# A change to a kernel

A Trainium2 kernel in Tile. Each change is traced through the code before it is run; then its result is given, and at the end why.

## The inputs

From the reference program:

~~~python
kernel_name = 'mk_prb_d1_jaxref_r2_d10c29'
_drawn_inputs = setup_inputs
def setup_inputs(seed: int=0):
    np.random.seed(seed)
    _w = jnp.asarray
    def _L0_attn_setup():
        import jax, jax.numpy as jnp
        import numpy as np
        B, S, D, H = (4, 1024, 512, 16)
        HD = D // H
        key = jax.random.key(seed)
        ks = jax.random.split(key, 5)
        s = 1.0 / np.sqrt(D)
        return {'x': jax.random.normal(ks[0], (B, S, D), dtype=jnp.float32), 'W_attn': jax.random.normal(ks[1], (D, 3 * D), dtype=jnp.float32) * s, 'b_attn': jnp.zeros((3 * D,), dtype=jnp.float32), 'W_proj': jax.random.normal(ks[2], (D, D), dtype=jnp.float32) * s, 'b_proj': jnp.zeros((D,), dtype=jnp.float32)}
    _L0_attn_in = _L0_attn_setup()
    def _L0_ffn_setup():
        import jax, jax.numpy as jnp
        import numpy as np
        BLOCK = 16
        _GRID = jnp.array([0.0, 0.5, 1.0, 1.5, 2.0, 3.0, 4.0, 6.0], dtype=jnp.float32)
        _MID = jnp.array([0.25, 0.75, 1.25, 1.75, 2.5, 3.5, 5.0], dtype=jnp.float32)
        def fp4_quant_dequant(x):
            shape = x.shape
            xb = x.reshape(shape[:-1] + (shape[-1] // BLOCK, BLOCK))
            scale = jnp.max(jnp.abs(xb), axis=-1, keepdims=True) / 6.0
            scale = jnp.maximum(scale, jnp.float32(1e-12))
            xn = xb / scale
            idx = jnp.searchsorted(_MID, jnp.abs(xn))
            q = _GRID[idx] * jnp.sign(xn) * scale
            return q.reshape(shape)
        def fp4_linear(x, w):
            xq = fp4_quant_dequant(x)
            wq = fp4_quant_dequant(w)
            return jnp.einsum('bsk,nk->bsn', xq, wq)
        key = jax.random.key(seed)
        k1, k2, k3, k4 = jax.random.split(key, 4)
        H, I = (512, 1408)
        x = jax.random.normal(k1, (4, 2048, H), dtype=jnp.float32)
        w_gate = jax.random.normal(k2, (I, H), dtype=jnp.float32) * 0.02
        w_up = jax.random.normal(k3, (I, H), dtype=jnp.float32) * 0.02
        w_down = jax.random.normal(k4, (H, I), dtype=jnp.float32) * 0.02
        return {'x': x, 'w_gate': w_gate, 'w_up': w_up, 'w_down': w_down}
    _L0_ffn_in = _L0_ffn_setup()
    _d = {'L0_attn_x': _L0_attn_in['x'], 'L0_attn_W_attn': _L0_attn_in['W_attn'], 'L0_attn_b_attn': _L0_attn_in['b_attn'], 'L0_attn_W_proj': _L0_attn_in['W_proj'], 'L0_attn_b_proj': _L0_attn_in['b_proj'], 'L0_ffn_w_gate': _L0_ffn_in['w_gate'], 'L0_ffn_w_up': _L0_ffn_in['w_up'], 'L0_ffn_w_down': _L0_ffn_in['w_down']}
    _x0 = _d['L0_attn_x']
    _d['L0_attn_x'] = jax.random.normal(jax.random.fold_in(jax.random.key(seed), 1), (8, 1024, 512), dtype=_x0.dtype)
    del _x0
    return _d
def setup_inputs(seed=0):
    import zlib
    import numpy as np
    out = dict(_drawn_inputs(seed))
    spreads = {'L0_attn_b_attn': (0.0, 0.1), 'L0_attn_b_proj': (0.0, 0.1)}
    factors = {}
    for name, (base, spread) in spreads.items():
        noise = np.random.default_rng([zlib.crc32(name.encode()), seed]).standard_normal(out[name].shape)
        drawn = base * np.exp(spread * noise) if base else spread * noise
        out[name] = jnp.asarray(drawn.astype(out[name].dtype))
    for name, factor in factors.items():
        out[name] = (out[name] * factor).astype(out[name].dtype)
    return out
~~~

## The kernel

This version passes the check below. Parts that the changes do not touch are left out, as marked.

~~~python
import itertools
from contextlib import ExitStack
import concourse.bass as bass
import concourse.tile as tile
from concourse import mybir
from concourse.masks import make_causal_mask, make_identity
from concourse._compat import with_exitstack
F32 = mybir.dt.float32
F32R = mybir.dt.float32r
BF16 = mybir.dt.bfloat16
I32 = mybir.dt.int32
AF = mybir.ActivationFunctionType
ALU = mybir.AluOpType
AX = mybir.AxisListType
PSUM = bass.MemoryType.PSUM
DRAM = bass.MemoryType.DRAM
P = 128
HEADS = 16
BLOCK = 16
EPS = 1e-5
MASKED = -1e30
@with_exitstack
# ... lines 23 to 34 left out
):
    nc = tc.nc
    B, S, D = x.shape
    I = w_gate.shape[0]
    HD = D // HEADS
    NC = D // P
    NI = I // P
    NT = S // P
    QT = 2
    QW = QT * P
    HPC = P // HD
    HU = 2
    NU = HEADS // HU
    assert NU == NT
    QG = 4
    W = QG * P
    AHEAD = 2 * NT
    LAG = 2
    LAST = NT + 2
    SOONER = 0.3
    QUEUE = 2.0
    LATE = 0.6
    SURE = 0.4
    SPREAD = 1.4
    HOP = 0.2
    TABLE = 1.3
    AHEAD_OF_OTHERS = 0.6
    SCALE = HD**-0.5
    CW = 4 * P
    chunks = [(c, min(CW, I - c)) for c in range(0, I, CW)]
    const = ctx.enter_context(tc.tile_pool(name="const", bufs=1))
    p1 = ctx.enter_context(tc.tile_pool(name="p1", bufs=1))
    p2 = ctx.enter_context(tc.tile_pool(name="p2", bufs=2))
    p3 = ctx.enter_context(tc.tile_pool(name="p3", bufs=3))
    p4 = ctx.enter_context(tc.tile_pool(name="p4", bufs=4))
    p5 = ctx.enter_context(tc.tile_pool(name="p5", bufs=5))
    p6 = ctx.enter_context(tc.tile_pool(name="p6", bufs=6))
    p8 = ctx.enter_context(tc.tile_pool(name="p8", bufs=8))
    dram = ctx.enter_context(tc.tile_pool(name="dram", bufs=6, space=DRAM))
    ps_g = ctx.enter_context(tc.tile_pool(name="ps_g", bufs=1, space=PSUM))
    ps_a = ctx.enter_context(tc.tile_pool(name="ps_a", bufs=1, space=PSUM))
    ident = const.tile([P, P], F32, name="ident")
    make_identity(nc, ident)
    mask = const.tile([P, P], F32, name="mask")
    make_causal_mask(nc, mask, mask_val=MASKED)
    power = const.tile([P, 1], F32, name="power")
    nc.gpsimd.memset(power, -0.5)
    pick_f = p2.tile([P, HPC, P], F32, name="full")
    pick = const.tile([P, HPC, P], F32R, name="pick")
# ... lines 84 to 87 left out
    zeros = p2.tile([P, W], F32, name="high")
    nc.gpsimd.memset(zeros, 0.0)
    shifts = []
    for k in range(2):
        sh = const.tile([P, W], F32R, name=f"shT{k}")
        nc.vector.tensor_copy(sh, zeros)
        shifts.append(sh)
    bqk = const.tile([P, 2, NC], F32, name="bqk")
    bv = const.tile([P, NC], F32, name="bv")
    bp = const.tile([P, D], F32, name="bp")
    wgT = const.tile([P, NC, I], F32, name="wgT")
    wuT = const.tile([P, NC, I], F32, name="wuT")
    wdT = const.tile([P, NI, D], F32, name="wdT")
    wa_in = w_attn.rearrange("(c p) f -> p c f", p=P)
    wp_in = w_proj.rearrange("(c p) f -> p c f", p=P)
    clock = [0.0]
    free = {"act": 0.0, "dve": 0.0, "pool": 0.0}
    table = [None]
    waiting_list = []
    def on(engine, us, after=0.0):
        free[engine] = max(free[engine], clock[0], after + HOP) + us
        return free[engine]
    def act(columns, after=0.0, function="other"):
        if function == "other":
            function = table[0]
        switch = TABLE if function != table[0] else 0.0
        table[0] = function
        return on("act", 0.17 + 0.00083 * columns + switch, after)
    def dve(us, after=0.0):
        return on("dve", us, after)
    def pool(us, after=0.0):
        return on("pool", us, after)
    class Later:
        def __init__(self, us, action):
            self.due, self.action = clock[0] + us, action
            waiting_list.append(self)
        def now(self):
            if self.action is not None:
                action, self.action = self.action, None
                action()
    def passed(us):
        end = clock[0] + us
        while True:
            due = [e for e in waiting_list if e.due <= end]
            if not due:
                break
            first = min(due, key=lambda e: e.due)
            waiting_list.remove(first)
            clock[0] = max(clock[0], first.due)
            first.now()
        clock[0] = end
    class Banks:
        def __init__(self):
            self.tiles = [ps_g.tile([P, W], F32, name=f"bank{k}") for k in range(6)]
            self.at = [0.0] * 6
            self.held = set()
        def when(self, count):
            return sorted(self.at)[count - 1] if count else 0.0
        def take(self):
            while len(self.held) == len(self.tiles):
                passed(0.2)
            k = min((k for k in range(len(self.tiles)) if k not in self.held), key=self.at.__getitem__)
            self.at[k] = float("inf")
            self.held.add(k)
            return k, self.tiles[k]
        def expect(self, k, time):
            self.at[k] = time
        def back(self, k, time):
            self.at[k] = time
            self.held.remove(k)
    banks = Banks()
    class Ring:
        def __init__(self, pool, name, src, count=None):
            self.pool, self.name, self.src, self.count = pool, name, src, count
            self.cols = itertools.cycle(range(0, src.shape[2], 2 * P))
            self.loaded, self.later = [], []
        def load_in(self, us):
            self.later.append(Later(us, self.load))
        def load(self):
            if self.count is not None:
                self.count -= 1
                if self.count < 0:
                    return
            col = next(self.cols)
            w = self.pool.tile([P, NC, 2 * P], F32, name=self.name)
            nc.sync.dma_start(out=w, in_=self.src[:, :, col : col + 2 * P])
            self.loaded.append(w)
        def take(self):
            while not self.loaded:
                self.later.pop(0).now()
            return self.loaded.pop(0)
    ring_a = Ring(p2, "wa", wa_in, B * NT // QT * 3 * D // (2 * P))
    ring_p = Ring(p1, "wp", wp_in)
    def load_biases():
        nc.sync.dma_start(out=bv, in_=b_attn[2 * D : 3 * D].rearrange("(c p) -> p c", p=P))
        nc.sync.dma_start(out=bp, in_=b_proj.partition_broadcast(P))
        wide = p1.tile([P, NC, P], F32, name="inv_y")
        nc.vector.tensor_copy(wide, bv.unsqueeze(2).broadcast_to([P, NC, P]))
        for half in range(2):
            wp = ring_p.take()
            k, bank = banks.take()
            pb = bank[:, : 2 * P]
            for c in range(NC):
                nc.tensor.matmul(pb, lhsT=wide[:, c, :], rhs=wp[:, c, :], start=(c == 0), stop=(c == NC - 1))
            cols = slice(half * 2 * P, (half + 1) * 2 * P)
            nc.vector.tensor_tensor(bp[:, cols], pb, bp[:, cols], ALU.add)
            ring_p.load()
            passed(1.8)
            banks.back(k, dve(0.4))
    running = []
    class Quantised:
        def __init__(self, src, w, xs, after=0.0):
            while len(running) > 1:
                running[0].done()
            running.append(self)
            self.out, self.end = xs, 0.0
            self.left = []
            start = max(0.0, after - clock[0])
            for wide, us, engine, action in self.operations(src, w, xs):
                us = us + wide * w / CW
                self.left.append(Later(start, lambda us=us, engine=engine, action=action: self.one(us, engine, action)))
                start += SPREAD * us
            self.expected = clock[0] + start
        def one(self, us, engine, action):
            action()
            self.end = on(engine, us, self.end)
        def ready(self):
            return self.expected if any(e.action for e in self.left) else self.end
        def wait(self):
            while self.ready() > clock[0] + 0.05:
                yield 0.0, self.ready(), 1
        def done(self):
            for entry in self.left:
                entry.now()
            if self in running:
                running.remove(self)
            return self.out
        def operations(self, src, w, xs):
            nb = w // BLOCK
            blocks = lambda a: a.rearrange("p (n e) -> p n e", e=BLOCK)
            spread = lambda a: a.unsqueeze(2).broadcast_to([P, nb, BLOCK])
            scale = p4.tile([P, CW // BLOCK], F32, name="scale")[:, :nb]
            inv = p4.tile([P, CW // BLOCK], F32, name="inv")[:, :nb]
            step = p2.tile([P, CW], F32, name="step")[:, :w]
            def scales():
                nc.vector.tensor_scalar(scale, scale, 1.0 / 6.0, 1e-12, ALU.mult, ALU.max)
                nc.vector.reciprocal(inv, scale)
                nc.vector.tensor_scalar_mul(inv, inv, 1.0 - 2.0**-24)
            def powers():
                nc.vector.tensor_scalar(
                    step.bitcast(I32), xs.bitcast(I32), 0x7F800000, None, ALU.bitwise_and
                )
                nc.vector.tensor_scalar(step, step, 1.0, 1.5 * 2.0**22, ALU.max, ALU.mult)
            return [
# ... lines 242 to 252 left out
                (0.7, 0.0, "dve", lambda: nc.vector.tensor_tensor(xs, xs, step, ALU.add)),
                (0.7, 0.0, "dve", lambda: nc.vector.tensor_tensor(xs, xs, step, ALU.subtract)),
                (0.7, 0.0, "dve", lambda: nc.vector.tensor_tensor(blocks(xs), blocks(xs), spread(scale), ALU.mult)),
            ]
    def transposed(dst, src, n):
        k, bank = banks.take()
        for i in range(n):
            nc.tensor.transpose(bank[:, i * P : (i + 1) * P], src[:, i * P : (i + 1) * P], ident)
        nc.scalar.copy(dst, bank[:, : n * P].rearrange("p (n e) -> p n e", e=P))
        end = act(n * P, clock[0] + 0.11 * n)
        banks.back(k, end)
        return end
    def weights_quantised():
        pieces = []
        for src, dst in ((w_gate, wgT), (w_up, wuT), (w_down, wdT)):
            rows, cols = src.shape
            for r in range(0, rows, P):
                for c in range(0, cols, CW):
                    pieces.append((src, dst, r, c, min(CW, cols - c)))
        def load(src, dst, r, c, w):
            raw = p3.tile([P, CW], F32, name="hid")[:, :w]
            nc.sync.dma_start(out=raw, in_=src[r : r + P, c : c + w])
            return raw
        loaded = [load(*piece) for piece in pieces[:3]]
        done = []
        yield 0.0, clock[0] + 4.0, 0
        for k, piece in enumerate(pieces):
            raw = loaded.pop(0)
            done.append((piece, Quantised(raw, piece[4], raw)))
            while len(done) > (1 if k + 1 < len(pieces) else 0):
                (_, dst, r, c, w), wq = done.pop(0)
                yield from wq.wait()
                transposed(dst[:, c // P : (c + w) // P, r : r + P], wq.done(), w // P)
                if len(pieces) > k + 2:
                    loaded.append(load(*pieces[k + 2]))
                yield 0.11 * w / P, 0.0, 0, 0.5
    def load_tokens(tl):
        tl.xt = p2.tile([P, D], F32, name="xt")
        nc.sync.dma_start(out=tl.xt, in_=x[tl.b, tl.t * P : (tl.t + 1) * P, :])
    def normed(tl):
        xt = tl.xt
        stats = p4.tile([P, 6], F32, name="stats")
        mv = p4.tile([P, 2], F32, name="mv")
        rstd = p4.tile([P, 1], F32, name="rstd")
        nc.vector.bn_stats(stats, xt)
        nc.vector.bn_aggr(mv, stats)
        nc.vector.tensor_scalar_add(rstd, mv[:, 1:2], EPS)
        nc.gpsimd.tensor_tensor(rstd, rstd, power, ALU.pow)
        yield 0.0, pool(0.6, dve(1.1)), 0
        nc.vector.tensor_scalar(xt, xt, mv[:, 0:1], rstd, ALU.subtract, ALU.mult)
        tl.ready = dve(0.57)
        tl.xn = dram.tile([P, D], F32, name="xn_kept", bufs=AHEAD + LAG + 4)
        tl.kept = Later(tl.ready - clock[0] + 0.5, lambda: nc.sync.dma_start(out=tl.xn, in_=xt))
    def prepare(tl):
        i = tl.t % QT
        if i == 0:
            tl.batch.xnT = p1.tile([P, NC, QW], F32, name="xnT")
        yield 0.0, tl.ready, 1
        end = transposed(tl.batch.xnT[:, :, i * P : (i + 1) * P], tl.xt, NC)
        yield 0.45, 0.0, 0
        tl.kept.now()
        if tl.n + 2 < N:
            load_tokens(tiles[tl.n + 2])
        if tl.n + 1 < N:
            yield from normed(tiles[tl.n + 1])
        if i == QT - 1:
            yield from project(tl.batch, tl.t // QT, end)
    stored = []
    def settle(entries):
        while entries:
            entries.pop(0).now()
    def quantised(tl):
        tl.kept.now()
        xs = p1.tile([P, CW], F32, name="xs")
        nc.sync.dma_start(out=xs, in_=tl.xn)
        yield 0.0, clock[0] + 5.0, 0
        xq = Quantised(xs, D, xs)
        yield from xq.wait()
        xqT = p3.tile([P, NC, P], F32, name="xqT")
        tl.there = transposed(xqT, xq.done(), NC)
        tl.xqT = xqT
        yield 0.45, 0.0, 0
    def project(batch, g, after):
        xnT = batch.xnT
        yield 0.0, after, 1
        for s in range(2):
            for f in range(0, NC, 2):
                wa = ring_a.take()
                k, bank = banks.take()
                pq = bank.rearrange("p (j t) -> p j t", j=2)
                for j in range(2):
                    for c in range(NC):
                        nc.tensor.matmul(
                            pq[:, j, :],
                            lhsT=wa[:, c, j * P : (j + 1) * P],
                            rhs=xnT[:, c, :],
                            start=(c == 0),
                            stop=(c == NC - 1),
                        )
                ring_a.load_in(3.44 + HOP)
                settle(stored)
                full = p2.tile([P, 2, QW], F32, name="full")
                for j in range(2):
                    nc.scalar.activation(
                        full[:, j, :],
                        pq[:, j, :],
                        AF.Identity,
                        bias=bqk[:, s, f + j : f + j + 1],
                        scale=SCALE if s == 0 else 1.0,
                    )
                    end = act(QW, clock[0] + 1.7 * (j + 1))
                banks.back(k, end)
                high = p2.tile([P, 2, QW], F32R, name="high")
                low = full.bitcast(F32R)
                def split(full=full, high=high, low=low):
                    nc.vector.tensor_copy(high, full)
                    nc.vector.tensor_tensor(low, full, high.bitcast(F32), ALU.subtract)
                    dve(1.15)
                def store(s=s, f=f, high=high, low=low):
                    for piece, part in ((0, high), (1, low)):
                        nc.sync.dma_start(
                            out=batch.qk[s, piece, f : f + 2, :, g * QW : (g + 1) * QW].rearrange("f p t -> p f t"),
                            in_=part.bitcast(F32),
                        )
                stored.append(Later(end - clock[0] - 0.3, split))
                stored.append(Later(end - clock[0] + 2.0, store))
                yield 3.44, 0.0, 1
        for f in range(0, NC, 2):
            wa = ring_a.take()
            k, bank = banks.take()
            pv = bank.rearrange("p (i t) -> p i t", i=QT)
            for i in range(QT):
                for c in range(NC):
                    nc.tensor.matmul(
                        pv[:, i, :],
                        lhsT=xnT[:, c, i * P : (i + 1) * P],
                        rhs=wa[:, c, :],
                        start=(c == 0),
                        stop=(c == NC - 1),
                    )
            ring_a.load_in(3.44 + HOP)
            settle(stored)
            v_out = p2.tile([P, QT, 2 * P], F32, name="full")
            nc.scalar.copy(v_out, pv)
            end = act(W, clock[0] + 3.44)
            banks.back(k, end)
            def store(f=f, v_out=v_out):
                nc.sync.dma_start(
                    out=batch.v[g * QT : (g + 1) * QT, :, f * P : (f + 2) * P].rearrange("t p e -> p t e"), in_=v_out
                )
            stored.append(Later(end - clock[0] + 0.5, store))
            yield 3.44, 0.0, 1
    def load_half(un, h):
        f, r0 = un.u * HU // HPC, un.u * HU % HPC
        for name, pool, s, pieces, lst in (("qs", p5, 0, (0, 0, 1, 1), un.qs), ("ks", p6, 1, (0, 1, 0, 1), un.ks)):
            tl = pool.tile([P, HU, W], F32R, name=name)
            for g, piece in enumerate(pieces):
                nc.sync.dma_start(
                    out=tl.bitcast(F32)[g * HD : (g + 1) * HD],
                    in_=un.batch.qk[s, piece, f, r0 * HD : (r0 + HU) * HD, h * W : (h + 1) * W].rearrange(
                        "(r d) t -> d r t", d=HD
                    ),
                )
            lst.append(tl)
    def load_values(un):
        for h in range(2):
            v = p4.tile([P, QG, HU * HD], F32, name="vs")
            cols = slice(un.u * HU * HD, (un.u + 1) * HU * HD)
            nc.sync.dma_start(
                out=v, in_=un.batch.v[h * QG : (h + 1) * QG, :, cols].rearrange("t p e -> p t e")
            )
            un.vs.append(v)
    def maxima(un):
        NK = QG * HU
        neg = p2.tile([P, 3, NK], F32, name="neg")
        sums = p2.tile([P, 3, NK], F32, name="row_sums")
        older = []
        def summed(bank, sc, n, kind, k, count):
            for j in range(count):
                part = sc[:, j * n : (j + 1) * n]
                nc.scalar.activation(
                    part,
                    part,
                    AF.Exp,
                    bias=neg[:, kind, k + j : k + j + 1],
# ... lines 438 to 482 left out
        least = p2.tile([P, NK], F32, name="least")
        nc.vector.tensor_tensor(least, neg[:, 1, :], neg[:, 2, :], ALU.min)
        gap = p2.tile([P, 2, NK], F32, name="gap")
        for part in range(2):
# ... lines 487 to 492 left out
        high = p2.tile([P, 2, NK], F32R, name="neg_high")
        stat = p2.tile([P, 3, 2, HU, QG], F32, name="stat")
# ... lines 495 to 504 left out
        statT = p2.tile([rows, P], F32, name="statT")
        nc.scalar.copy(statT, pt[:rows, :P])
        end = act(P, clock[0] + 0.15)
        banks.back(bank, end)
        def store():
            un.shift = dram.tile([2, 2, HU, W], F32, name="shift_kept")
            nc.sync.dma_start(
                out=un.shift.rearrange("e q r (i p) -> (e q r i) p", p=P), in_=statT[: 2 * 2 * NK, :]
            )
            nc.sync.dma_start(
                out=un.batch.inverses[un.u].rearrange("q r (i p) -> (q r i) p", p=P), in_=statT[2 * 2 * NK :, :]
            )
            Later(3.0, load)
        def load():
            un.shT = shifts[un.n % 2]
            for q in range(2):
                for r in range(HU):
                    row = (q * HU + r) * HD
                    nc.sync.dma_start(out=un.shT.bitcast(F32)[row : row + 2, :], in_=un.shift[:, q, r, :])
            un.ready = clock[0] + 4.0
        Later(end - clock[0] + 0.5, store)
        yield 0.15, 0.0, 0
    def weigh(un):
# ... lines 528 to 532 left out
        def loads(Q):
            if un.n + 2 < N:
                load_half(units[un.n + 2], Q)
            if un.n + 1 < N and Q == 0:
                load_values(units[un.n + 1])
        yield 0.0, un.ready, 2
        for Q in range(2):
            Later(1.0, lambda Q=Q: loads(Q))
            y = ps_a.tile([P, W], F32, name="y")
            last = (Q + 1) * QG - 1
            waiting = []
            def weighted():
                for j, r, pr, q0 in waiting:
                    h, jj = j // QG, j % QG
                    row = (j % 2 * HU + r) * HD
# ... lines 548 to 555 left out
                    )
                return 0.3 + (W - min(q0 for _, _, _, q0 in waiting)) * 0.0017
            ready = 0.0
            for j in range(last + 1):
# ... lines 560 to 562 left out
                for r in range(HU):
# ... lines 564 to 574 left out
                    pr = p8.tile([P, W], F32, name="pr")
# ... lines 576 to 593 left out
                    fresh.append((j, r, pr, 0 if j < 2 else q0))
                if j % 2 == 0 and waiting:
                    yield 2 * cost, max(ready, emptied), 0
                    yield weighted(), 0.0, 2
# ... lines 598 to 604 left out
            yu = p1.tile([P, W], F32, name="yu")
            nc.scalar.copy(yu, y)
            emptied = act(W, clock[0] + cost)
            def store(Q=Q, yu=yu):
                rows = slice(r0 * HD, (r0 + HU) * HD)
                for part in range(2):
                    nc.sync.dma_start(
                        out=un.batch.y[part, f, rows, Q * W : (Q + 1) * W],
                        in_=yu[part * HU * HD : (part + 1) * HU * HD, :],
                    )
                un.batch.units_done += Q
            Later(emptied - clock[0] + 0.5, store)
            yield cost, 0.0, 2
    def network(tiles):
        emptied = [0.0]
        def turn(job):
            yield from job.hq.wait()
            job.hqT = p2.tile([P, CW // P, P], F32, name="hqT")
            job.turned = transposed(job.hqT[:, : job.w // P, :], job.hq.done(), job.w // P)
            yield 0.11 * job.w / P, 0.0, 0
        def down(job):
            tl = job.tl
            yield 0.0, max(job.turned, emptied[0] if job.i0 == 0 else 0.0), 0
            if job.i0 == 0:
                tl.acc = ps_a.tile([P, D], F32, name="acc")
                tl.xr = p3.tile([P, D], F32, name="res")
                nc.sync.dma_start(out=tl.xr, in_=x[tl.b, tl.t * P : (tl.t + 1) * P, :])
                def with_bias():
                    nc.gpsimd.tensor_tensor(tl.xr, tl.xr, bp, ALU.add)
                    pool(1.35)
                tl.biased = Later(6.0, with_bias)
            for j in range(job.w // P):
# ... lines 637 to 640 left out
                if i == NI - 1:
# ... lines 642 to 645 left out
                    tl.part = dram.tile([P, D], F32, name="part_kept", bufs=NT + 10)
# ... lines 647 to 651 left out
        def product(job, wT):
# ... lines 653 to 657 left out
            for c in range(NC):
                nc.tensor.matmul(
# ... lines 660 to 662 left out
                    start=(c == 0),
                    stop=(c == NC - 1),
                )
                if c == 1:
                    yield 1.72 * job.w / CW, 0.0, 0
        def gated(job):
            job.hid = p3.tile([P, CW], F32, name="hid")[:, : job.w]
            nc.scalar.activation(job.hid, job.g, AF.Silu)
            job.gated = act(job.w, clock[0] + 1.72 * job.w / CW, "silu")
            banks.back(job.bank, job.gated)
        def hidden(job):
            nc.vector.tensor_tensor(job.hid, job.hid, job.g, ALU.mult)
            end = dve(0.7, max(job.gated, clock[0] + 1.72 * job.w / CW))
            banks.back(job.bank, end)
            job.hq = Quantised(job.hid, job.w, job.hid, end)
        def jobs():
            for tl in tiles:
                for i0, w in chunks:
                    yield Job(tl, i0, w)
        stream = jobs()
        older = []
        while True:
            pair = [job for job in (next(stream, None), next(stream, None)) if job is not None]
            if not pair and not older:
                return
            for job in pair:
                yield from product(job, wgT)
                if job is pair[-1]:
                    for each in pair:
                        gated(each)
                yield 1.72 * job.w / CW, 0.0, 0
            if older:
                yield from down(older[0])
            for k, job in enumerate(pair):
                yield from product(job, wuT)
                hidden(job)
                yield 1.72 * job.w / CW, 0.0, 0
                if k == 0 and older[1:]:
                    yield from turn(older[1])
            if older[1:]:
                if not pair:
                    yield from turn(older[1])
                yield from down(older[1])
            if pair:
                yield from turn(pair[0])
            older = pair
    resident = []
    def finish(tl):
        t = tl.t
        while tl.batch.units_done < NU or tl.stored is None:
            yield 0.0, clock[0] + 1.0, 0
        def load_part():
            tl.stored.now()
            part = p3.tile([P, D], F32, name="res")
            nc.sync.dma_start(out=part, in_=tl.part)
            return part
        cols = slice(t * P, (t + 1) * P)
        parts = []
        for part in range(2):
            yT = p1.tile([P, NC, P], F32, name=f"yT{part}")
            nc.sync.dma_start(out=yT, in_=tl.batch.y[part, :, :, cols].rearrange("f p t -> p f t"))
            parts.append(yT)
        yT, more = parts
        inv = p1.tile([P, NC, P], F32, name="inv_y")
        heads = tl.batch.inverses.rearrange("(f u) q r t -> q u r f t", u=HPC // HU)
        for r in range(HPC):
            nc.sync.dma_start(
                out=inv[r * HD : (r + 1) * HD],
                in_=heads[t // QG, r // HU, r % HU, :, t % QG * P : (t % QG + 1) * P].partition_broadcast(HD),
            )
        part = load_part()
        yield 0.0, clock[0] + 6.0, 0, 1.0
        nc.vector.tensor_tensor(yT, yT, more, ALU.add)
        nc.vector.tensor_tensor(yT, yT, inv, ALU.mult)
        yield 0.0, dve(1.5), 1, 1.0
        for half in range(2):
            k, bank = banks.take()
            po = bank[:, : 2 * P]
            cols = slice(half * 2 * P, (half + 1) * 2 * P)
            wp = resident[half] if resident else ring_p.take()
            for c in range(NC):
                nc.tensor.matmul(po, lhsT=yT[:, c, :], rhs=wp[:, c, :], start=(c == 0), stop=(c == NC - 1))
            if not resident:
                ring_p.load_in(1.72 + HOP)
            def add(part=part, cols=cols, po=po, k=k):
                nc.vector.tensor_tensor(part[:, cols], po, part[:, cols], ALU.add)
                banks.back(k, dve(0.42))
            added = Later(1.72 + HOP, add)
            yield 1.72, 0.0 if resident else clock[0] + 6.0, 1 - half
        def store():
            added.now()
            nc.sync.dma_start(out=out[tl.b, t * P : (t + 1) * P, :], in_=part)
        Later(2.0, store)
    class Batch:
        def __init__(self):
            self.qk = dram.tile([2, 2, NC, P, S], F32, name="qk_kept")
            self.v = dram.tile([NT, P, D], F32, name="v_kept")
            self.y = dram.tile([2, NC, P, S], F32, name="y_kept")
            self.inverses = dram.tile([NU, 2, HU, W], F32, name="inv_kept")
            self.units_done = 0
    class Job:
        def __init__(self, tl, i0, w):
            self.tl, self.i0, self.w = tl, i0, w
    class Tile:
        def __init__(self, n):
            self.n, self.b, self.t = n, n // NT, n % NT
            self.part, self.stored, self.xqT, self.ready = None, None, None, 0.0
    class Unit:
        def __init__(self, n):
            self.n, self.b, self.u = n, n // NU, n % NU
            self.qs, self.ks, self.vs, self.shT, self.ready = [], [], [], None, 0.0
        @property
        def batch(self):
            return batches[self.b]
    class Stream:
        def __init__(self, parts):
            self.parts, self.steps = iter(parts), iter(())
            self.at, self.ready, self.banks = 0.0, 0.0, 0
        def step(self):
            while True:
                said = next(self.steps, None)
                if said is not None:
                    break
                part = next(self.parts, None)
                if part is None:
                    return False
                self.steps, self.total, self.begin, self.length = part
                self.done = 0.0
                if self.begin > self.at:
                    self.at = self.begin
                    return True
            cost, self.ready, self.banks = said[:3]
            self.done += said[-1] if len(said) > 3 else cost
            self.at = self.begin + self.length * min(self.done / self.total, 1.0)
            passed(cost)
            return True
    def merge(live):
        start = lambda s: max(s.ready, banks.when(s.banks))
        while live:
            least = min(s.at for s in live)
            near = [s for s in live if s.at - least < AHEAD_OF_OTHERS]
            now = [s for s in near if start(s) <= clock[0] - SURE]
            now = now or [s for s in near if start(s) <= clock[0] + 0.05]
            if now:
                s = min(now, key=lambda s: s.at)
            else:
                s = min(near, key=start)
                if start(s) == float("inf"):
                    s = min(live, key=start)
                if start(s) > clock[0]:
                    passed(start(s) - clock[0])
            if not s.step():
                live.remove(s)
    def run(steps):
        merge([Stream([(steps, 1.0, 0.0, 1.0)])])
    def up_to(steps, total, over=[0.0]):
        total += over[0]
        spent = 0.0
        if steps in said_last:
            yield (0.0,) + said_last[steps]
        while spent < total:
            said = next(steps, None)
            if said is None:
                said_last.pop(steps, None)
                return
            said_last[steps] = said[1:3]
            spent += said[-1] if len(said) > 3 else said[0]
            yield said
        over[0] = total - spent
    said_last = {}
    N = B * NT
    PIECES = sum((w.shape[0] // P) * -(-w.shape[1] // CW) for w in (w_gate, w_up, w_down))
    EARLY = PIECES - 6
    tiles = [Tile(n) for n in range(N)]
    units = [Unit(n) for n in range(N)]
    batches = []
    units_begun = [-1]
    def begin(n):
        tl = tiles[n]
        if tl.t == 0:
            batches.append(Batch())
        tl.batch = batches[tl.b]
        return prepare(tl)
    with tc.manual_schedule(
        engines={
            mybir.EngineType.PE,
            mybir.EngineType.Activation,
            mybir.EngineType.DVE,
            mybir.EngineType.Pool,
            mybir.EngineType.SP,
        }
    ):
        load_tokens(tiles[0])
        load_tokens(tiles[1])
        nc.sync.dma_start(out=bqk, in_=b_attn[0 : 2 * D].rearrange("(s c p) -> p s c", p=P, c=NC))
        nc.vector.tensor_scalar_mul(bqk[:, 0, :], bqk[:, 0, :], SCALE)
        ring_a.load()
        ring_a.load()
        run(normed(tiles[0]))
        weights_steps = weights_quantised()
        part, late = EARLY * 0.25, [0.0]
        def prepared(first, last):
            return itertools.chain(*(begin(n) for n in range(first, last)))
        merge(
            [
                Stream([(prepared(0, NT), 10.8 * NT, 0.0, 1.0)]),
                Stream([(up_to(weights_steps, part, late), part, 0.0, 1.0)]),
            ]
        )
        settle(stored)
        ring_p.load()
        for n, h in ((0, 0), (0, 1), (1, 0), (1, 1)):
            load_half(units[n], h)
        load_values(units[0])
        net = network(tiles)
        TILE = sum(4 * 1.72 * w / CW + w / P * 0.97 for _, w in chunks)
        def first_maxima():
            yield 0.0, clock[0] + 6.0, 1
            yield from maxima(units[0])
        merge(
            [
                Stream([(prepared(NT, AHEAD), 10.8 * NT, 0.0, 1.0)]),
                Stream([(up_to(weights_steps, part, late), part, 0.0, 1.0)]),
                Stream([(first_maxima(), 6.0, 0.3, 0.7)]),
            ]
        )
        load_biases()
        def last_weights():
            for half in range(2):
                wp = p2.tile([P, NC, 2 * P], F32, name="wa")
                nc.sync.dma_start(out=wp, in_=wp_in[:, :, half * 2 * P : (half + 1) * 2 * P])
                resident.append(wp)
            yield 0.0, 0.0, 0
        def networks():
            yield weights_steps, (PIECES - EARLY) * 0.5, 0.0, LAG
            for n in range(N):
                yield up_to(net, TILE), TILE, n + LAG, 1.0
        def preparations():
            for n in range(AHEAD, N, QT):
                yield prepared(n, n + QT), 10.8 * QT, n - AHEAD, QT
            yield last_weights(), 1.0, N - AHEAD + 1, 0.0
        merge(
            [
                Stream((weigh(un), 17.5, un.n, 1.0) for un in units),
                Stream((maxima(un), 6.0, un.n - 1 - SOONER, 1.0) for un in units[1:]),
                Stream(networks()),
                Stream((quantised(tl), 0.45, tl.n + LAG - 1, 0.5) for tl in tiles),
                Stream(preparations()),
                Stream((finish(tl), 4.5, tl.n + LAST, 1.0) for tl in tiles),
            ]
        )
        passed(100.0)
_INS = [
    "L0_attn_x",
# ... lines 917 to 924 left out
_OUTS = [((8, 1024, 512), "float32")]
def kernel(**inputs):
    import numpy as _np
    import concourse.bacc as _bacc
    import concourse.tile as _tile
    from concourse import mybir as _mybir
    from concourse.bass_utils import run_bass_kernel_spmd as _run
    nc = _bacc.Bacc("TRN2", target_bir_lowering=False, num_devices=1)
    arrays, args = {}, []
    for name in _INS:
        a = _np.ascontiguousarray(inputs[name])
        arrays[f"in_{name}_dram"] = a
        args.append(nc.dram_tensor(f"in_{name}_dram", a.shape, _mybir.dt.from_np(a.dtype), kind="ExternalInput").ap())
    for i, (shape, dtype) in enumerate(_OUTS):
        dt = _mybir.dt.from_np(_np.dtype(dtype))
        args.append(nc.dram_tensor(f"out_{i}_dram", shape, dt, kind="ExternalOutput").ap())
# ... lines 941 to 946 left out
~~~

## The check

Each version is built for the chip and then run in the instruction-level simulator with its race detector on. The run must end, and the outputs must be finite and agree with the reference within bounds. A version can fail by a data race, a semaphore race, a deadlock, NaN or inf, wrong values, a read of memory that it has not written, or a refusal by the build. The simulator fills memory that was never written with NaN and refuses most reads of bytes that still belong to an earlier tile. Tile gives a tile its slot at its first write; tiles of one tag take their slots in the order in which the code first writes them, while other ready work may be reordered; a deadlock over slots is found when the kernel is built.

## Change 1, to the kernel above

~~~diff
--- before.py
+++ after.py
@@ -176,7 +176,7 @@
             while not self.loaded:
                 self.later.pop(0).now()
             return self.loaded.pop(0)
-    ring_a = Ring(p2, "wa", wa_in, B * NT // QT * 3 * D // (2 * P))
+    ring_a = Ring(p2, "wa", wa_in, (B * NT - AHEAD) // QT * 3 * D // (2 * P))
     ring_p = Ring(p1, "wp", wp_in)
     def load_biases():
         nc.sync.dma_start(out=bv, in_=b_attn[2 * D : 3 * D].rearrange("(c p) -> p c", p=P))
@@ -298,25 +298,31 @@
         nc.vector.bn_aggr(mv, stats)
         nc.vector.tensor_scalar_add(rstd, mv[:, 1:2], EPS)
         nc.gpsimd.tensor_tensor(rstd, rstd, power, ALU.pow)
-        yield 0.0, pool(0.6, dve(1.1)), 0
-        nc.vector.tensor_scalar(xt, xt, mv[:, 0:1], rstd, ALU.subtract, ALU.mult)
-        tl.ready = dve(0.57)
-        tl.xn = dram.tile([P, D], F32, name="xn_kept", bufs=AHEAD + LAG + 4)
-        tl.kept = Later(tl.ready - clock[0] + 0.5, lambda: nc.sync.dma_start(out=tl.xn, in_=xt))
-    def prepare(tl):
-        i = tl.t % QT
-        if i == 0:
-            tl.batch.xnT = p1.tile([P, NC, QW], F32, name="xnT")
-        yield 0.0, tl.ready, 1
-        end = transposed(tl.batch.xnT[:, :, i * P : (i + 1) * P], tl.xt, NC)
-        yield 0.45, 0.0, 0
-        tl.kept.now()
-        if tl.n + 2 < N:
-            load_tokens(tiles[tl.n + 2])
-        if tl.n + 1 < N:
-            yield from normed(tiles[tl.n + 1])
-        if i == QT - 1:
-            yield from project(tl.batch, tl.t // QT, end)
+        end = pool(0.6, dve(1.1))
+        def apply():
+            nc.vector.tensor_scalar(xt, xt, mv[:, 0:1], rstd, ALU.subtract, ALU.mult)
+            tl.ready = dve(0.57)
+            tl.xn = dram.tile([P, D], F32, name="xn_kept", bufs=AHEAD + LAG + 4)
+            tl.kept = Later(tl.ready - clock[0] + 0.5, lambda: nc.sync.dma_start(out=tl.xn, in_=xt))
+        tl.applied = Later(end - clock[0] + HOP, apply)
+    def prepare(n):
+        pair = tiles[n : n + QT]
+        if pair[0].t == 0:
+            batches.append(Batch())
+        batch = batches[pair[0].b]
+        xnT = p1.tile([P, NC, QW], F32, name="xnT")
+        for i, tl in enumerate(pair):
+            while tl.applied is None:
+                yield 0.0, clock[0] + 0.5, 0
+            tl.applied.now()
+            yield 0.0, tl.ready, 1
+            end = transposed(xnT[:, :, i * P : (i + 1) * P], tl.xt, NC)
+            yield 0.45, 0.0, 0
+            tl.kept.now()
+        for i, tl in enumerate(tiles[n + QT : n + 2 * QT]):
+            Later(0.5 + i, lambda tl=tl: load_tokens(tl))
+            Later(6.0 + 2 * i, lambda tl=tl: normed(tl))
+        yield from project(batch, xnT, pair[0].t // QT, end, n < AHEAD)
     stored = []
     def settle(entries):
         while entries:
@@ -332,24 +338,29 @@
         tl.there = transposed(xqT, xq.done(), NC)
         tl.xqT = xqT
         yield 0.45, 0.0, 0
-    def project(batch, g, after):
-        xnT = batch.xnT
+    resident_a = []
+    def project(batch, xnT, g, after, first):
         yield 0.0, after, 1
         for s in range(2):
             for f in range(0, NC, 2):
-                wa = ring_a.take()
+                if first:
+                    halves = [w[:, :, :] for w in resident_a[s * NC + f : s * NC + f + 2]]
+                else:
+                    wa = ring_a.take()
+                    halves = [wa[:, :, j * P : (j + 1) * P] for j in range(2)]
                 k, bank = banks.take()
                 pq = bank.rearrange("p (j t) -> p j t", j=2)
                 for j in range(2):
                     for c in range(NC):
                         nc.tensor.matmul(
                             pq[:, j, :],
-                            lhsT=wa[:, c, j * P : (j + 1) * P],
+                            lhsT=halves[j][:, c, :],
                             rhs=xnT[:, c, :],
                             start=(c == 0),
                             stop=(c == NC - 1),
                         )
-                ring_a.load_in(3.44 + HOP)
+                if not first:
+                    ring_a.load_in(3.44 + HOP)
                 settle(stored)
                 full = p2.tile([P, 2, QW], F32, name="full")
                 for j in range(2):
@@ -378,7 +389,7 @@
                 stored.append(Later(end - clock[0] + 2.0, store))
                 yield 3.44, 0.0, 1
         for f in range(0, NC, 2):
-            wa = ring_a.take()
+            wa = resident_a[2 * NC + f // 2] if first else ring_a.take()
             k, bank = banks.take()
             pv = bank.rearrange("p (i t) -> p i t", i=QT)
             for i in range(QT):
@@ -390,7 +401,8 @@
                         start=(c == 0),
                         stop=(c == NC - 1),
                     )
-            ring_a.load_in(3.44 + HOP)
+            if not first:
+                ring_a.load_in(3.44 + HOP)
             settle(stored)
             v_out = p2.tile([P, QT, 2 * P], F32, name="full")
             nc.scalar.copy(v_out, pv)
@@ -707,31 +719,41 @@
                 yield from turn(pair[0])
             older = pair
     resident = []
-    def finish(tl):
+    def fetch(tl):
         t = tl.t
-        while tl.batch.units_done < NU or tl.stored is None:
-            yield 0.0, clock[0] + 1.0, 0
-        def load_part():
-            tl.stored.now()
-            part = p3.tile([P, D], F32, name="res")
-            nc.sync.dma_start(out=part, in_=tl.part)
-            return part
         cols = slice(t * P, (t + 1) * P)
-        parts = []
-        for part in range(2):
-            yT = p1.tile([P, NC, P], F32, name=f"yT{part}")
+        if tl.b == B - 1:
+            both = p6.tile([P, 2, NC, P], F32, name="ks")
+            parts = [both[:, part] for part in range(2)]
+            inv = p5.tile([P, NC, P], F32, name="qs")
+        else:
+            parts = [p1.tile([P, NC, P], F32, name=f"yT{part}") for part in range(2)]
+            inv = p1.tile([P, NC, P], F32, name="inv_y")
+        for part, yT in enumerate(parts):
             nc.sync.dma_start(out=yT, in_=tl.batch.y[part, :, :, cols].rearrange("f p t -> p f t"))
-            parts.append(yT)
-        yT, more = parts
-        inv = p1.tile([P, NC, P], F32, name="inv_y")
         heads = tl.batch.inverses.rearrange("(f u) q r t -> q u r f t", u=HPC // HU)
         for r in range(HPC):
             nc.sync.dma_start(
                 out=inv[r * HD : (r + 1) * HD],
                 in_=heads[t // QG, r // HU, r % HU, :, t % QG * P : (t % QG + 1) * P].partition_broadcast(HD),
             )
-        part = load_part()
-        yield 0.0, clock[0] + 6.0, 0, 1.0
+        tl.stored.now()
+        part = p3.tile([P, D], F32, name="res")
+        nc.sync.dma_start(out=part, in_=tl.part)
+        tl.inputs = parts[0], parts[1], inv, part
+        tl.fetched = clock[0] + 6.0
+    def finish(tl):
+        t = tl.t
+        while tl.batch.units_done < NU or tl.stored is None:
+            yield 0.0, clock[0] + 1.0, 0
+        if tl.fetched is None:
+            fetch(tl)
+        yield 0.0, tl.fetched, 0, 1.0
+        if tl.b == B - 1:
+            for later in tiles[tl.n + 1 : tl.n + 3]:
+                if later.stored is not None and later.fetched is None:
+                    fetch(later)
+        yT, more, inv, part = tl.inputs
         nc.vector.tensor_tensor(yT, yT, more, ALU.add)
         nc.vector.tensor_tensor(yT, yT, inv, ALU.mult)
         yield 0.0, dve(1.5), 1, 1.0
@@ -766,7 +788,10 @@
     class Tile:
         def __init__(self, n):
             self.n, self.b, self.t = n, n // NT, n % NT
-            self.part, self.stored, self.xqT, self.ready = None, None, None, 0.0
+            self.part, self.stored, self.xqT, self.applied, self.fetched = None, None, None, None, None
+        @property
+        def batch(self):
+            return batches[self.b]
     class Unit:
         def __init__(self, n):
             self.n, self.b, self.u = n, n // NU, n % NU
@@ -837,12 +862,6 @@
     units = [Unit(n) for n in range(N)]
     batches = []
     units_begun = [-1]
-    def begin(n):
-        tl = tiles[n]
-        if tl.t == 0:
-            batches.append(Batch())
-        tl.batch = batches[tl.b]
-        return prepare(tl)
     with tc.manual_schedule(
         engines={
             mybir.EngineType.PE,
@@ -852,17 +871,25 @@
             mybir.EngineType.SP,
         }
     ):
-        load_tokens(tiles[0])
-        load_tokens(tiles[1])
+        for tl in tiles[:QT]:
+            load_tokens(tl)
+        for k in range(2 * NC):
+            w = p8.tile([P, NC, P], F32, name="pr")
+            nc.sync.dma_start(out=w, in_=wa_in[:, :, k * P : (k + 1) * P])
+            resident_a.append(w)
         nc.sync.dma_start(out=bqk, in_=b_attn[0 : 2 * D].rearrange("(s c p) -> p s c", p=P, c=NC))
         nc.vector.tensor_scalar_mul(bqk[:, 0, :], bqk[:, 0, :], SCALE)
-        ring_a.load()
-        ring_a.load()
-        run(normed(tiles[0]))
+        passed(3.0)
+        for tl in tiles[:QT]:
+            normed(tl)
         weights_steps = weights_quantised()
+        for col in range(2 * D, 3 * D, 2 * P):
+            w = p2.tile([P, NC, 2 * P], F32, name="wa")
+            nc.sync.dma_start(out=w, in_=wa_in[:, :, col : col + 2 * P])
+            resident_a.append(w)
         part, late = EARLY * 0.25, [0.0]
         def prepared(first, last):
-            return itertools.chain(*(begin(n) for n in range(first, last)))
+            return itertools.chain(*(prepare(n) for n in range(first, last, QT)))
         merge(
             [
                 Stream([(prepared(0, NT), 10.8 * NT, 0.0, 1.0)]),
@@ -886,6 +913,8 @@
                 Stream([(first_maxima(), 6.0, 0.3, 0.7)]),
             ]
         )
+        ring_a.load()
+        ring_a.load()
         load_biases()
         def last_weights():
             for half in range(2):
~~~

### Trace

1. Hunks, in the diff's order.
 - `ring_a` count: 64 tiles become 48, so 24 pairs × 6 = 144 loads, tag `wa`.
 - `normed` loses its yield. The scaling moves into `apply`, a `Later` held in `tl.applied`. `prepare(n)` takes a pair; tags `xt`, `xnT`, `xn_kept`.
 - `project` takes `xnT` and `first`. When `first` is true, weights come from `resident_a`.
 - `fetch` is split out of `finish`. The last batch uses tags `ks` (p6) and `qs` (p5), and up to two later tiles are fetched early; tag `res` (p3).
 - `Tile` gets `applied`, `fetched` and a `batch` property; `ready` is dropped from the constructor. `begin` is removed.
 - Start-up: eight `pr` tiles (p8), two `wa` tiles, direct `normed` calls. The two `ring_a.load()` calls move after the second merge.

2. Weight indexing. `resident_a[k]` for k = 0..7 holds columns k·128. For s=0, f=0 the slice is [0:2], and for s=1, f=2 it is [6:8]; both match columns s·512+f·128. The V weights use 8 + f//2 = 8, 9, which are columns 1024 and 1280. All are correct. The `pr` tiles are 4·128·4 = 2048 bytes, the same as `[P, W]` F32. Eight fit in eight slots, and the printed `weigh` starts only after both preparatory merges, when every matmul reading them has been written. Whether the left-out lines of `maxima` take `pr` cannot be seen.

3. Ring. Its first column is 0 and it runs six columns per pair. Pairs n=16..62 number 24, giving 144 takes; loads are two initial ones plus `load_in` calls cut off at 144. The initial loads reuse the slots of `resident_a[8]` and `[9]`, whose last readers (pair 14) are already issued. `last_weights` follows all of them. No column is misplaced.

4. `normed`/`prepare`. Is `tl.ready` read before it is set? `tl.applied.now()` either runs `apply` or finds it already run, and `apply` sets `ready`, `xn` and `kept`. The `while tl.applied is None` loop covers pairs whose `normed` has not fired. Load at 0.5+i comes before normed at 6+2i, and `passed` takes the smallest due first. `xt` has two slots; tiles n+2 and n+3 are loaded after the transposes and both `kept.now()` calls of pair n. `stats`, `mv` and `rstd` have four slots and at most two live. All consistent.

5. `xn_kept` has bufs = 16+2+4 = 22. At position p, tiles up to p+19 may be written, and tile p−3 is read by `quantised` at position p−2. `xnT` has one slot, with pairs strictly in sequence. Batches are appended when a pair starts, and batch 2 is appended near position 0 while unit 16 is loaded around 14. Nothing is missing.

6. `fetch` on `ks` and `qs` for batch 7. `both` is 2·4·128·4 = 4096 bytes, equal to `[P, HU, W]`; `inv` is 2048 bytes in a 4096-byte slot. `finish` proceeds only when `units_done` reaches 8, after the last weigh has written its matmuls, so older `ks` and `qs` readers precede. Few fetched tiles are outstanding, against 6 and 5 slots. These tags hold.

7. `res`, with three slots. A part tile is released only after both `add`s and the output DMA in `store`, which is `Later(2.0, store)`. How many parts are live in the last batch? Let `finish(56)` resume at time T with `part` 56 loaded. The loop `tiles[tl.n + 1 : tl.n + 3]` fetches 57 and 58 if stored, giving `fetched` = T+6. Three `res` tiles are live: 56, 57, 58.

8. Continue the clock, with no other stream left. `yield 0.0, dve(1.5)` brings T+1.5; the halves cost 1.72 each, since `resident` is set, giving T+4.94. The second `add` is due at T+1.5+1.72+1.92 = T+5.14. At the next step the generator registers `store`, due T+6.94, and ends. `Stream.step` takes `finish(57)` at once: begin is 67, and `at` is 66+min(5.44/4.5, 1) = 67. Tile 57 is already fetched, so it yields with ready T+6, and `merge` calls `passed(1.06)` to reach T+6.0.

9. At T+6.0 `finish(57)` resumes. Tile 58 is fetched; tile 59 is fetched now. Its `part` is the fourth in the sequence 56, 57, 58, 59 of tag `res`, so its first write, the DMA from `tl.part`, needs the slot of part 56. Part 56 still has its output DMA unissued until T+6.94. Under the manual schedule that DMA is written later on the same `nc.sync` queue. The load of 59 therefore waits for a store standing behind it in its own queue: a cycle.

10. Could it be escaped because 59 is not yet stored, or because another stream moves the clock? The network ends near position 66, where the last batch's finishing starts, so stored tiles soon abound. If it is still live, its own `tl.xr` also takes `res` behind three live parts, which gives the same cycle. If tile 59 is skipped once, `finish(58)` meets the same count: it starts at about T+10.94, finds `fetched` T+6 already past and fetches 60 at once, while the store of 57 is due T+12.94. With parts 57..60 in order, 60 needs 57's slot. The old code fetched one part per `finish`, after the preceding tile, and so held two at most.

11. Setting `tl.stored` lies in the left-out lines of `down`. The printed loop in `finish` requires it for all of 56..63, so the lookahead condition becomes true in the tail.

12. Weighing. Weights, ring, `xt`, `xn_kept`, `ks` and `qs` are sound. The two-tile lookahead on three `res` slots with a delayed store requires a fourth live tile, and the SP queue then waits on itself. This is a slot deadlock, expected when the kernel is built, before any value is computed.

Verdict before the run: it deadlocks (chance of passing: 9 in 100).

### Result

The version deadlocked.

~~~text
DeadlockException: Deadlock detected!
Tile res_32803 (needed by I-32804, InstDMACopy from kernel.py::742) is waiting for a slot of tag 'res' (without tag= or offset=, a tile's tag is its name) of pool 'p3' (bufs=3); all of that tag's slots are held by res_32732, res_32764, res_32793.
If the tiles on a line above must be live at the same time, raise bufs= for their tag or give some of them another tag.
  line 970, in kernel: with _tile.TileContext(nc) as tc:
~~~

## Trying a fix

The message stops `fetch`'s load at line 742: `res_32803` needs a slot of `res`, and `res_32732`, `res_32764` and `res_32793` hold all three. One `fetch` in the last batch makes three tiles and seven DMAs, so the numbers 32793 and 32803, ten apart, are two fetches with nothing between. That fits the loop over `tiles[tl.n + 1 : tl.n + 3]` first reaching 57 and 58, earlier than step 9's tile 59; part 56 and likely a network's `tl.xr` hold the rest. Their releasing instructions are written later, while the load blocks the SP queue. The added lookahead set it off. A repair can give these parts slots outside `res`. The idle `pr` slots serve, as `ks` and `qs` already do; flushing only `store` would not free a `tl.xr`.

~~~diff
--- before.py
+++ after.py
@@ -739,5 +739,5 @@
             )
         tl.stored.now()
-        part = p3.tile([P, D], F32, name="res")
+        part = p8.tile([P, D], F32, name="pr") if tl.b == B - 1 else p3.tile([P, D], F32, name="res")
         nc.sync.dma_start(out=part, in_=tl.part)
         tl.inputs = parts[0], parts[1], inv, part
~~~

Last-batch fetches begin only after `units_done` reaches 8, when every printed reader of `pr` is written. A part takes 512 floats, exactly a `pr` tile's 2048 bytes, so no space is added, and about four live parts fit eight slots. `res` keeps the network's tiles and earlier batches' single parts, as before the change. The remaining risk is a fault hidden behind this build stop, in left-out lines or in the start-up loads. Chance of passing: 85 in 100.

The patched version passed the check.

The pass confirms that moving the last batch's parts off `res` removes the shortage, and that eight `pr` slots suffice with `ks` and `qs` as changed; it does not show which tiles held `res`. The patched version was not run on a chip. The patch cures the fault for the check and keeps the whole lookahead; the load of a last-batch part now waits for the earlier readers of a `pr` slot instead of those of a `res` slot. A second half of a wider `qs` tile would be another place for the part.

## Why change 1 failed

The rule comes from the message: a tile whose tag has no free slot can be written only after a holder's last use; and in a manually given order that use must not be written behind that write on the same engine. Before the change each `finish` loaded only its own part, so at most two parts were live, one of them waiting for its `store`, and three slots also left room for one `tl.xr`. The lookahead removed that margin.

On a chip. The build stops while the instructions are being ordered, so no program exists and nothing reaches a chip.

The trace in hindsight. The trace's verdict was right: the lookahead on three `res` slots deadlocks at the build. That `Later(2.0, store)` delayed the release of a holder, as steps 9 and 12 have it, is not shown: if the loop was fetching 57 and 58, the `add`s of parts 56 and 57 were not yet written either, and the oldest holder may be a `tl.xr`. Step 9's "Its `part` is the fourth in the sequence 56, 57, 58, 59" is false for this build: on that path two `tensor_tensor`, eight matmuls and two `add`s (12 instructions) would lie between the third and fourth tiles, but ids 32793 and 32803 leave room for one fetch only. Step 7's "Three `res` tiles are live: 56, 57, 58" probably fails too: on the likely reading part 58 is the tile that got no slot. Step 8's premise "with no other stream left" is therefore doubtful. Step 10 did consider a live `tl.xr`, but placed it last, not among the possible holders. Steps 2 and 11 touched left-out lines. The patched version settles that the slots of `ks`, `qs` and `pr` suffice and that no second fault stops the check.

To carry over. When a change fetches ahead into a tag, count every tile of that tag live at once, including those of other streams and those whose last use is not yet written, such as a deferred store, against `bufs`. Do this for each call of the lookahead loop.
